# A change to a kernel

A Trainium2 kernel in Tile for eight cores. Each change is traced through the code before it is run; then its result is given, and at the end why.

## The inputs

From the reference program:

~~~python
kernel_name = 'mk_xattn_ffn_d1_seqx_r8_9e0a65'
~~~

The reference program's inputs, by name, type and shape, before any split over the cores:

~~~text
x: bfloat16 [32, 56, 256]
ctx_1024: bfloat16 [32, 1500, 128]
L0_xattn_Wq: bfloat16 [256, 256]
L0_xattn_bq: bfloat16 [256]
L0_xattn_Wk: bfloat16 [128, 256]
L0_xattn_bk: bfloat16 [256]
L0_xattn_Wv: bfloat16 [128, 256]
L0_xattn_bv: bfloat16 [256]
L0_xattn_Wkv_dca: bfloat16 [128, 512]
L0_xattn_bkv_dca: bfloat16 [512]
L0_xattn_qn_w: bfloat16 [16]
L0_xattn_qn_b: bfloat16 [16]
L0_xattn_kn_w: bfloat16 [16]
L0_xattn_kn_b: bfloat16 [16]
L0_xattn_kn_dca_w: bfloat16 [16]
L0_xattn_kn_dca_b: bfloat16 [16]
L0_xattn_Wo: bfloat16 [256, 256]
L0_xattn_bo: bfloat16 [256]
L0_ffn_Wr: bfloat16 [256, 32]
L0_ffn_Wg: bfloat16 [32, 256, 176]
L0_ffn_Wu: bfloat16 [32, 256, 176]
L0_ffn_Wd: bfloat16 [32, 176, 256]
L0_ffn_Wsg: bfloat16 [256, 704]
L0_ffn_Wsu: bfloat16 [256, 704]
L0_ffn_Wsd: bfloat16 [704, 256]
L0_ffn_Wse: bfloat16 [256, 1]
~~~

## The kernel

This version passes the check below. Parts that the changes do not touch are left out, as marked.

~~~python
import numpy as np
import contextlib
import ml_dtypes
import concourse.bass as bass
from concourse import mybir
BF = mybir.dt.bfloat16
F32 = mybir.dt.float32
AF = mybir.ActivationFunctionType
ALU = mybir.AluOpType
AX = mybir.AxisListType
ALL8 = ("core_a", "core_b", "hbm")
G8 = [list(range(8))]
# ... lines 13 to 18 left out
def bc(ap, axis, n):
    sh = list(ap.shape)
    sh[axis] = n
    return ap.broadcast_to(sh)
# ... lines 23 to 37 left out
    for hf in range(2):
# ... lines 39 to 48 left out
    for hf in range(2):
# ... lines 50 to 64 left out
def kernel(tc, ins, outs):
    nc = tc.nc
    V, S, T, P = nc.vector, nc.scalar, nc.tensor, nc.gpsimd
    ET = mybir.EngineType
    W = {k.replace("L0_xattn_", "").replace("L0_ffn_", ""): v for k, v in ins.items()}
# ... lines 70 to 75 left out
    with contextlib.ExitStack() as es:
        cp = es.enter_context(tc.tile_pool(name="cp", bufs=1))
        wp = es.enter_context(tc.tile_pool(name="wp", bufs=2))
        ps_s = es.enter_context(tc.tile_pool(name="ps_s", bufs=2, space=bass.MemoryType.PSUM))
        ps_z = es.enter_context(tc.tile_pool(name="ps_z", bufs=1, space=bass.MemoryType.PSUM))
# ... lines 81 to 83 left out
        def wps(shape, dt=F32):
            return ps_w.tile(shape, dt, tag="w", name="w")
        def bps_(shape, dt=F32):
            return ps_b.tile(shape, dt, tag="b", name="b")
# ... lines 88 to 114 left out
        warm = cp.tile([128, 512], BF, name="warm")
        V.memset(warm[:], 0.0)
        V.memset(xt[32:64], 0.0)
        V.memset(xt[96:128], 0.0)
        eps6 = cp.tile([128, 1], F32, name="eps6")
# ... lines 120 to 125 stand in the diff
        V.memset(eighth[:], 0.125)
        V.memset(yT[:, :, 1488:1536], 0.0)
        V.memset(yd[:], 0.0)
        Vball = cp.tile([128, 2, 12, 16, 32], BF, name="Vball")
        Vb = [Vball[:, i] for i in range(2)]
# ... lines 131 to 133 left out
        P.dma_start(out=Wcat[:, 0, :], in_=W["Wk"][:, :])
        P.dma_start(out=Wcat[:, 1, :], in_=W["Wv"][:, :])
        for a in range(2):
            nc.scalar.dma_start(out=xt[64 * a : 64 * a + 56], in_=xj[bass.ds(pid_a, 1), a].rearrange("o t i c -> (o t) i c"))
        def load_y(j):
            src = ctx[bass.ds(pid_s + 8 * j, 1), :, :].rearrange("a t c -> (a t) c")
            nc.sync.dma_start_transpose(out=yT[:, j, 0:1408], in_=src[0:1408, :])
            nc.sync.dma_start_transpose(out=yT[:, j, 1408:1488], in_=src[1404:1484, :])
        load_y(0)
        S.preload_act_table_set("natural_log_exp_and_others")
        for hf, nm in ((0, "bk"), (1, "bv")):
            b2 = W[nm][:].rearrange("(h two d) -> two h d", two=2, d=16)
            P.dma_start(out=braw[:, hf : hf + 1], in_=b2[0].unsqueeze(2))
        P.dma_start(out=C[:, 0:nfirst], in_=cst_d[:, 0:nfirst])
        P.dma_start(out=Wq_t[:], in_=W["Wq"][:, :].rearrange("(k p) n -> p k n", p=128))
        P.dma_start(out=rows[:, 0, :], in_=W["bq"][:].unsqueeze(0))
        vecs = ("qn_w", "qn_b", "kn_w", "kn_dca_w")
        for i in range(4):
            nc.sync.dma_start(out=nvec[:, i : i + 1], in_=bc(W[vecs[i]][:].unsqueeze(0).unsqueeze(2), 0, 8))
        load_y(1)
        pid_v = nc.vector.partition_id()
        def warmup(n):
            wt = ps_b.tile([128, 512], F32, tag="b", name="b")
            for _ in range(n):
                mm(wt[:], warm[:, 0:128], warm[:], True, True)
        warmup(9)
        def late_loads_1():
# ... lines 161 to 163 left out
            nc.sync.dma_start(out=rows[:, 2, :], in_=W["bkv_dca"][0:256].unsqueeze(0))
        def late_loads_2():
            load_y(2)
            nc.sync.dma_start(out=rows[:, 1, :], in_=W["bo"][:].unsqueeze(0))
            nc.sync.dma_start(out=Wo_t[:], in_=W["Wo"][:, :].rearrange("(k p) n -> p k n", p=128))
            for hf, nm in ((0, "bk"), (1, "bv")):
                b2 = W[nm][:].rearrange("(h two d) -> two h d", two=2, d=16)
                nc.sync.dma_start(out=braw[:, 4 + hf : 5 + hf], in_=b2[1].unsqueeze(2))
            bd = W["bkv_dca"][:].rearrange("(k p) -> p k", p=128)
            nc.sync.dma_start(out=braw[:, 6:8], in_=bd[:, 2:4])
        def late_loads_3():
            load_y(3)
            nc.sync.dma_start(out=C[:, nfirst:], in_=cst_d[:, nfirst:])
            nc.sync.dma_start(out=wl[:], in_=bc(wl_d[bass.ds(pid_s, 1), :], 0, 128))
# ... lines 178 to 192 left out
        def wk_prep(hf):
            h8 = slice(8 * hf, 8 * hf + 8)
            V.reduce_sum(wmean[:, h8], wc4[:, h8, 0, :], axis=AX.X)
            V.tensor_scalar(wmean[:, h8], wmean[:, h8], 1.0 / 16, None, op0=ALU.mult)
            V.tensor_tensor(WKm[:, h8], wc4[:, h8, 0, :], bc(wmean[:, h8].unsqueeze(2), 2, 16), ALU.subtract)
# ... lines 198 to 201 left out
        qmask = cp.tile([128, 4, 4], F32, name="qmask")
        st = cp.tile([128, 2, 6], F32, name="qst")
        mv = cp.tile([128, 2, 2], F32, name="qmv")
        rs = cp.tile([128, 2], F32, name="qrs")
        xln = cp.tile([128, 2, 256], BF, name="xln")
        xlT = cp.tile([128, 2, 2, 128], BF, name="xlT")
# ... lines 208 to 215 stand in the diff
            mm(bps[:], cc("cent"), braw[:, 0:2], True, True)
            V.tensor_copy(bT[:], bps[:])
        qn = cp.tile([128, 2, 16, 16], F32, name="qn")
        QB = [cp.tile([128, 2, 4, 4, 56], BF if m == 0 else F32, name="QB%d" % m) for m in range(2)]
        hmq = cp.tile([128, 2, 2, 16], F32, name="hmq")
        tqs = cp.tile([128, 2, 2, 2, 64], F32, name="tqs")
        nsq = cp.tile([128, 2, 2], F32, name="nsq")
        nmax = cp.tile([128, 1], F32, name="nmax")
        ffc = cp.tile([128, 1], F32, name="ffc")
        flag_i = cp.tile([1, 1], mybir.dt.int32, name="flag_i")
        def coefs():
# ... lines 227 to 237 stand in the diff
        def xl_transpose(J, alloc):
            tp = alloc([128, 2, 128], BF)
# ... lines 240 to 257 stand in the diff
            src = tqs[:, J, :, j0 % 2 : j0 % 2 + nj, 0:56]
            if eng is S:
# ... lines 260 to 281 stand in the diff
            kst[j] = dict(
                kc=wp.tile([128, 2, 1536], BF, tag="kc", name="kc"),
                sq=wp.tile([128, 2, 1536], BF, tag="sq", name="sq", bufs=1),
            )
        def k_unit(j, c, hf, evac, sqeng, kp=None, nt=4):
            if kp is None:
                kp = wps([128, 512])[:]
            k_mm(j, c, hf, kp, nt)
            k_post(j, c, hf, evac, sqeng, kp)
        def k_mm(j, c, hf, kp, nt=1):
# ... lines 292 to 295 left out
        def k_post(j, c, hf, evac, sqeng, kp):
            d = kst[j]
            cs = slice(512 * c, 512 * c + 512)
            kc, sq = d["kc"], d["sq"]
            if evac == "v":
                V.tensor_scalar(kc[:, hf, cs], kp, bT[:, hf : hf + 1], None, op0=ALU.add)
            else:
                S.activation(kc[:, hf, cs], kp, AF.Identity, bias=bT[:, hf : hf + 1])
            if sqeng == "p":
                P.tensor_tensor(sq[:, hf, cs], kc[:, hf, cs], kc[:, hf, cs], ALU.mult)
            elif sqeng == "v":
                V.tensor_tensor(sq[:, hf, cs], kc[:, hf, cs], kc[:, hf, cs], ALU.mult)
            else:
                S.activation(sq[:, hf, cs], kp, AF.Square, bias=bT[:, hf : hf + 1])
        def k_var(j, chunks, alloc=wps):
            d = kst[j]
            o_ = cols["blkv"][0]
            vp = alloc([128, 512])
            d["vp"] = vp
            for hf in range(2):
                for n_, c in enumerate(chunks):
                    mm(vp[32 * n_ : 32 * n_ + 32, :], C[:, o_ + 32 * hf : o_ + 32 * hf + 32], d["sq"][:, hf, 512 * c : 512 * c + 512], hf == 0, hf == 1)
        def k_rstd(j, chunks):
# ... lines 319 to 323 left out
            S.activation(lnv[0:r], d["vp"][0:r], AF.Ln, bias=eps6[0:r, :])
            S.activation(rstd[0:r], lnv[0:r], AF.Exp, scale=-0.5)
        def k_rep(j, chunks):
            d = kst[j]
            d["rep"] = wp.tile([128, 2, 1536], BF, tag="rep", name="rep", bufs=1)
            for n_, c in enumerate(chunks):
                for hf in range(2):
                    src = d["rstd"][32 * n_ + 8 * hf : 32 * n_ + 8 * hf + 8, :]
                    nc.sync.dma_start(out=d["rep"][:, hf, 512 * c : 512 * c + 512], in_=bc(src.unsqueeze(1), 1, 16))
        def kn_alloc(j):
            kst[j]["kn"] = wp.tile([128, 2, 1536], BF, tag="kn", name="kn")
        def k_mul(j, c, hf, eng):
# ... lines 336 to 339 left out
            eng.tensor_tensor(d["kn"][:, hf, cs], d["kc"][:, hf, cs], d["rep"][:, hf, cs], ALU.mult)
        def v_unit(j, u, eng="v", nt=4):
            vb = Vb[j % 2]
            t = 2 * u
            vp = wps([128, 2, 256])
# ... lines 345 to 349 left out
            if t < 10:
                if eng == "v":
                    V.tensor_copy(vb[:, t : t + 2, :, 0:16], vv)
                else:
                    S.activation(vb[:, t : t + 2, :, 0:16], vv, AF.Copy)
            else:
                V.tensor_copy(vb[:, t, :, 0:16], vv[:, 0])
                V.tensor_scalar(vb[:, t + 1, :, 0:16], vv[:, 1], csc[:, 1:2], None, op0=ALU.mult)
        def vinit(i, lo, hi):
            P.memset(Vb[i][:, lo:hi, :, 16:32], 1.0)
        def vinit_last(i):
            P.tensor_copy(Vb[i][:, 11, :, 16:32], bc(bc(csc[:, 1:2].unsqueeze(2), 1, 16), 2, 16))
        stile, ptile, ztile = {}, {}, {}
        def qk(j, t, shift=None):
            s = sps([128, 2, 512])
            stile[j, t] = s
            if shift:
                for rg in range(2):
                    mm(s[:, rg, 0:448], shift[0], shift[1 + rg], True, False)
            kn = kst[j]["kn"]
            for hf in range(2):
                for rg in range(2):
                    r = slice(64 * rg, 64 * rg + 64)
                    mm(s[:, rg, 224 * hf : 224 * hf + 224], kn[r, hf, 128 * t : 128 * t + 128], QB[0][r, hf, j].rearrange("p a b -> p (a b)"), not shift, True)
# ... lines 374 to 380 stand in the diff
                ztile[j] = ps_z.tile([128, 4, 56], F32, tag="z", name="z")
            z = ztile[j]
            for i in range(4):
                rg, hf = i // 2, i % 2
                for g in range(4):
                    mm(z[32 * g : 32 * g + 32, i, :], vb[:, t, hf * 8 + rg * 4 + g, :], p[:, rg, 224 * hf + 56 * g : 224 * hf + 56 * g + 56], t == 0 and i == 0, t == 11)
        vd = cp.tile([128, 16, 32], F32, name="vd")
        kd = cp.tile([128, 16, 16], F32, name="kd")
        hmd = cp.tile([128, 2, 16], F32, name="hmd")
        ydT = cp.tile([128, 128], BF, name="ydT")
        kdT = cp.tile([128, 2, 128], F32, name="kdT")
        pd = cp.tile([128, 2, 448], F32, name="pd")
        def dca_prep():
            yp_ = bps_([128, 128], BF)
            T.transpose(yp_[:], yd[:], ident)
            V.tensor_copy(ydT[:], yp_[:])
            P.memset(vd[:, :, 16:32], 1.0)
            yield
            kv = bps_([128, 2, 256])
# ... lines 400 to 417 stand in the diff
                    mm(sd[32 * j : 32 * j + 32, 224 * hf : 224 * hf + 224], kdT[r, hf, 32 * j : 32 * j + 32], QB[1][r, hf, j].rearrange("p a b -> p (a b)"), True, True)
            return sd
        def dca_pv(z, j):
            r = slice(32 * j, 32 * j + 16)
            for i in range(4):
                rg, hf = i // 2, i % 2
                for g in range(4):
                    mm(z[32 * g : 32 * g + 32, i, :], vd[r, hf * 8 + rg * 4 + g, :], pd[r, rg, 224 * hf + 56 * g : 224 * hf + 56 * g + 56], True, True)
# ... lines 426 to 428 left out
        def startup():
            k_alloc(0)
            kp = [wps([128, 512]) for _ in range(2)]
# ... lines 432 to 434 left out
            V.bn_aggr(mv[:, 0], st[:, 0])
            P.tensor_copy(identf[:], ident)
            S.activation(rs[:, 0:1], mv[:, 0, 1:2], AF.Ln, bias=eps5[:])
            S.activation(rs[:, 0:1], rs[:, 0:1], AF.Exp, scale=-0.5)
            V.tensor_scalar(xln[:, 0, :], xt[:, 0, :], mv[:, 0, 0:1], rs[:, 0:1], op0=ALU.subtract, op1=ALU.mult)
            k_mm(0, 0, 0, kp[0][:])
            k_mm(0, 0, 1, kp[1][:])
            warmup(3)
            bps = ps_z.tile([128, 2], F32, tag="z", name="z")
            bias_cols(bps)
            xl_transpose(0, bps_)
# ... lines 446 to 452 stand in the diff
            k_var(0, (0,), lambda sh: ps_z.tile(sh, F32, tag="z", name="z"))
            k_post(0, 1, 0, "a", "p", kp2[:, 0, :])
            k_post(0, 1, 1, "a", "p", kp2[:, 1, :])
            kp3 = [wps([128, 512]) for _ in range(2)]
            for hf in range(2):
                k_mm(0, 2, hf, kp3[hf][:])
            warmup(3)
            next(q0)
            k_rstd(0, (0,))
            q_coefs()
            next(q0)
# ... lines 464 to 467 left out
            for hf in range(2):
                mm(rp[:, hf, :], C[0:32, o_ + 128 * hf : o_ + 128 * hf + 128], kst[0]["rstd"][0:32, :], True, True)
            for h4 in range(4):
                build_q(0, 0, 1, h4, V if h4 < 2 else S)
            for hf in range(2):
# ... lines 473 to 478 stand in the diff
            V.tensor_copy(csc[:], C[:, cols["scol"][0] : cols["scol"][0] + 3])
            vinit_last(0)
            for h4 in range(4):
                build_q(0, 1, 1, h4, P)
            P.memset(zs[:, :, :, 56:64], 1.0)
            P.memset(zs[:, :, :, 120:128], 1.0)
# ... lines 485 to 488 left out
        def chain(*gs):
            for g in gs:
                yield from g
        def q1_steps():
            V.tensor_scalar(xln[:, 1, :], xt[:, 1, :], mv[:, 1, 0:1], rs[:, 1:2], op0=ALU.subtract, op1=ALU.mult)
            yield
# ... lines 495 to 507 stand in the diff
                T.transpose(zt[:, i].rearrange("p a b -> p (a b)"), zsrc[:, i, :], identf[:])
            rd = wp.tile([128, 4, 4], F32, tag="rd", name="rd")
            V.reciprocal(rd[:], zt[:, :, :, 16])
            V.tensor_tensor(
                dst.rearrange("p (hf rg g d) -> p rg hf g d", hf=2, rg=2, g=4),
                zt[:, :, :, 0:16].rearrange("p (rg hf) g d -> p rg hf g d", rg=2),
                bc(rd[:].rearrange("p (rg hf) g -> p rg hf g", rg=2).unsqueeze(4), 4, 16),
# ... lines 515 to 524 stand in the diff
            for a in range(2):
                zd = bps_([128, 4, 56])
                dca_pv(zd, 2 * J + a)
                V.tensor_copy(zs[:, 1, :, 64 * a : 64 * a + 56], zd[:])
                yield
            normalise(zs[:, 1], cxd[:, J, :], bps_)
            yield
        def bias_steps():
            bvf = cp.tile([128, 2], F32, name="bvf")
            V.tensor_tensor(bvf[:], braw[:, 4:6], braw[:, 6:8], ALU.add)
            bvs = cp.tile([128, 2, 2], BF, name="bvs")
            V.tensor_copy(bvs[:, 0, :], bvf[:])
            V.tensor_tensor(bvs[:, 1, :], bvf[:], bvs[:, 0, :], ALU.subtract)
            yield
            bops = bps_([128, 256])
            for i in range(2):
                for k in range(2):
                    T.matmul(bops[:], bc(bvs[:, i, k : k + 1], 1, 128), Wo_t[:, k, :], start=(k == 0 and i == 0), stop=False)
            T.matmul(bops[:], onesr[0:1, :], rows[:, 1, :], start=False, stop=True)
            V.tensor_tensor(xBf[:], bc(bops[:].unsqueeze(1), 1, 2), xt[:], ALU.add)
            yield
        def wlo_steps():
            V.tensor_copy(wlf[:], wl[:])
            for r in range(8):
                V.scalar_tensor_tensor(wlo[:, r, :], cc("same"), wlf[:, r : r + 1], cc("cross"), op0=ALU.mult, op1=ALU.add)
                if r % 2:
                    yield
# ... lines 552 to 556 left out
        sgate = cp.tile([128, 2], F32, name="sgate")
# ... lines 558 to 566 left out
        am = cp.tile([88, 2, 128], BF, name="am")
# ... lines 568 to 574 left out
        def post(J, alloc):
            cf = wp.tile([128, 256], F32, tag="cf", name="cf", bufs=1)
            normalise(zs[:, 0], cf[:], alloc)
            V.tensor_tensor(cf[:], cf[:], cxd[:, J, :], ALU.add)
            cs_ = wp.tile([128, 2, 256], BF, tag="cs", name="cs", bufs=1)
            V.tensor_copy(cs_[:, 0], cf[:])
            V.tensor_tensor(cs_[:, 1], cf[:], cs_[:, 0], ALU.subtract)
            yield
            yield
            ct = alloc([128, 4, 128], BF)
            for k in range(4):
                T.transpose(ct[:, k, :], cs_[:, k // 2, 128 * (k % 2) : 128 * (k % 2) + 128], ident)
            cT = wp.tile([128, 4, 128], BF, tag="cT", name="cT", bufs=1)
            V.tensor_copy(cT[:], ct[:])
            yield
            ap_ = alloc([128, 256])
            for k in range(4):
                T.matmul(ap_[:], cT[:, k, :], Wo_t[:, k % 2, :], start=(k == 0), stop=(k == 3))
            V.tensor_tensor(x1[:, J, :], ap_[:], xBf[:, J, :], ALU.add)
            st2 = wp.tile([128, 6], F32, tag="st2", name="st2")
            mv2 = wp.tile([128, 2], F32, tag="mv2", name="mv2")
            V.bn_stats(st2[:], x1[:, J, :])
# ... lines 597 to 604 stand in the diff
            ht = alloc([128, 2, 128], BF)
            for k in range(2):
                T.transpose(ht[:, k, :], hb[:, J, 128 * k : 128 * k + 128], ident)
            V.tensor_copy(hTall[:, J], ht[:])
            V.tensor_tensor(hl[:], hf32[:], hb[:, J, 0:256], ALU.subtract)
            yield
        def gate(lcol, J, scale):
            e1 = wp.tile([128, 1], F32, tag="e1", name="e1")
            V.tensor_scalar(e1[:], lcol, -80.0, None, op0=ALU.max)
            S.activation(e1[:], e1[:], AF.Exp, scale=-1.0)
            V.tensor_scalar(e1[:], e1[:], 1.0, 1.0 / scale, op0=ALU.add, op1=ALU.mult)
            V.reciprocal(sgate[:, J : J + 1], e1[:])
        def choose(J, alloc):
            ht = alloc([128, 2, 128], BF)
            for k in range(2):
                T.transpose(ht[:, k, :], hl[:, 128 * k : 128 * k + 128], ident)
            V.tensor_copy(hlT[:], ht[:])
            yield
            lp = alloc([128, 33])
            for k in range(2):
                T.matmul(lp[:], hTall[:, J, k, :], Wr_t[:, k, :], start=(k == 0), stop=False)
            for k in range(2):
                T.matmul(lp[:], hlT[:, k, :], Wr_t[:, k, :], start=False, stop=(k == 1))
            lg = wp.tile([128, 33], F32, tag="lg", name="lg")
            V.tensor_copy(lg[:], lp[:])
            m8 = wp.tile([128, 8], F32, tag="m8", name="m8")
            V.max(m8[:], lg[:, 0:32])
            V.tensor_scalar(hb[:, J, 256:288], lg[:, 0:32], m8[:, 3:4], csc[:, 2:3], op0=ALU.is_ge, op1=ALU.mult)
            with tc.collective(replica_groups=G8, shared_outs=[ev[:]], sems=1) as cl:
                (rsem,) = cl.sems
                cl.remote_dma_broadcast_einops(ev[:], hb[:, J, :], remote_sem=rsem, repeat="R p f -> S p R f")
                cl.wait_inc(rsem, 16, acquire=[ev[:]])
            yield
            nm = wp.tile([128, 2], F32, tag="nm", name="nm")
            V.tensor_scalar(nm[:, 0:1], m8[:, 0:1], -1.0, None, op0=ALU.mult)
            e_ = wp.tile([128, 32], F32, tag="e_", name="e_")
            S.activation(e_[:], lg[:, 0:32], AF.Exp, bias=nm[:, 0:1])
            if J == 0:
                gate(lg[:, 32:33], 0, 0.5)
            yield
            V.tensor_tensor(e_[:], e_[:], hb[:, J, 256:288], ALU.mult)
            V.reduce_sum(nm[:, 1:2], e_[:], axis=AX.X)
            V.tensor_scalar(nm[:, 1:2], nm[:, 1:2], 0.5, None, op0=ALU.max)
            V.reciprocal(nm[:, 1:2], nm[:, 1:2])
            V.tensor_scalar(wfull[:], e_[:], nm[:, 1:2], None, op0=ALU.mult)
            yield
        def route(J, alloc):
# ... lines 652 to 657 left out
            V.tensor_scalar(ng[:], mo[:, 0:8, :], -4096.0, 4096.0, op0=ALU.mult, op1=ALU.add)
            yield
            pp = alloc([128, 8, 4])
            mm(pp[:], cc("tri"), mo[:, 0:8, :], True, False)
            for r in range(8):
                mm(pp[:, 0 : r + 1, :], cc("cross"), bc(mo[:, r : r + 1, :], 1, r + 1), False, r == 7 and J == 0)
                if r < 7:
                    mm(pp[:, r + 1 : 8, :], cc("samecross"), bc(mo[:, r : r + 1, :], 1, 7 - r), False, False)
            if J:
                mm(pp[:], cc("onesv"), bc(mo[:, 8:9, :], 1, 8), False, True)
            V.tensor_tensor(ng[:], ng[:], pp[:], ALU.add)
            sel = wp.tile([128, 32, 32], BF, tag="sel", name="sel", bufs=1)
            V.tensor_tensor(sel[:], bc(ng[:].rearrange("p a b -> p (a b)").unsqueeze(2), 2, 32), bc(cc("iota").unsqueeze(1), 1, 32), ALU.is_equal)
            yield
            pt = alloc([32, 2, 128])
# ... lines 673 to 680 left out
            for k in range(2):
                xp = alloc([128, 128])
# ... lines 683 to 686 left out
            if J == 0:
                bt = wp.tile([128, 32], F32, tag="bt", name="bt")
                V.reduce_sum(bt[:], mk.rearrange("p r e -> p e r"), axis=AX.X)
                V.tensor_copy(base[:], bt[:])
                cn = alloc([128, 32])
                mm(cn[:], cc("onesv"), base[:], True, True)
                mn = wp.tile([1, 1], F32, tag="mn", name="mn")
                V.tensor_reduce(mn[:], cn[0:1, :], axis=AX.X, op=ALU.min)
# ... lines 695 to 708 stand in the diff
            for q in range(2):
                wb = alloc([128, 4, 128])
                for k in range(4):
                    mm(wb[:, k, :], exm[:, 128 * (4 * q + k) : 128 * (4 * q + k) + 128], pw[:, 1, :], True, True)
                wbs = wp.tile([128, 4, 128], F32, tag="wbs", name="wbs", bufs=1)
                S.activation(wbs[:].rearrange("p a b -> p (a b)"), wb[:].rearrange("p a b -> p (a b)"), AF.Copy)
                yield
                pb = alloc([128, 4, 128])
                for k in range(4):
                    mm(pb[:, k, :], exm[:, 128 * (4 * q + k) : 128 * (4 * q + k) + 128], pw[:, 0, :], True, True)
                V.scalar_tensor_tensor(CT[:, 4 * q : 4 * q + 4, :], pb[:], csc[:, 0:1], wbs[:], op0=ALU.is_equal, op1=ALU.mult)
                yield
        def experts(J, alloc):
            gu = alloc([88, 2, 2, 128])
            for f in range(2):
                for i, w_ in enumerate((Wg, Wu)):
# ... lines 725 to 731 stand in the diff
                for e in range(4):
                    mm(yp[32 * e : 32 * e + 32, :], am[:, f, 32 * e : 32 * e + 32], Wd[:, e, f, :], f == 0, f == 1)
            V.tensor_scalar(ye[:], yp[:], 0.5, None, op0=ALU.mult)
            with tc.collective(replica_groups=G8, shared_outs=[yall[:]], sems=1) as cl:
                (rsem,) = cl.sems
                cl.remote_dma_broadcast_einops(yall[:], ye[:], remote_sem=rsem, repeat="R p f -> S p R f")
                cl.wait_inc(rsem, 16, acquire=[yall[:]])
            yield
        def combine(J, alloc):
            cpz = alloc([128, 256])
            for k in range(8):
                T.matmul(cpz[:], CT[:, k, :], yall[:, k, :], start=(k == 0), stop=(k == 7))
            V.tensor_tensor(x1[:, J, :], cpz[:], x1[:, J, :], ALU.add)
            yield
        def shared_mm(J, f0, nf, gu):
            for i, w_ in enumerate((Wsg, Wsu)):
# ... lines 748 to 755 stand in the diff
                T.matmul(sp[:], act[:, J, f, :], Wsd[:, f, :], start=(f == 0), stop=(f == 7))
            V.scalar_tensor_tensor(fin[:, J, :], sp[:], sgate[:, J : J + 1], x1[:, J, :], op0=ALU.mult, op1=ALU.add)
        oj = out[:, :, :].rearrange("(i a r) t c -> a i t r c", r=8, a=2)
        def put_out(J):
            with tc.collective(replica_groups=G8, shared_outs=[fall[:, J]], sems=1) as cl:
                (rsem,) = cl.sems
                cl.remote_dma_broadcast_einops(fall[:, J], fin[:, J, :], remote_sem=rsem, repeat="R p f -> S p R f")
                cl.wait_inc(rsem, 16, acquire=[fall[:, J]])
            for a in range(2):
                nc.sync.dma_start(out=oj[a, J], in_=fall[64 * a : 64 * a + 56, J])
        def shared_steps(J, alloc):
# ... lines 767 to 776 stand in the diff
                input_ln(J)
                xl_transpose(J, bps_)
                for _ in q_path(J, bps_):
                    pass
                for m in range(2):
                    for h4 in range(4):
                        build_q(m, 2 * J, 2, h4, V)
# ... lines 784 to 787 left out
            def col_max(src, nj):
                tm = bps_([112, 4, 128])
                for c in range(4):
                    T.transpose(tm[:, c, :], src[:, 112 * c : 112 * c + 112], identf[:])
                if nj == 1:
                    V.reduce_max(m_[0:112, :, 0], tm[:], axis=AX.X)
                else:
                    V.reduce_max(m_[0:112], tm[:].rearrange("p c (j k) -> p c j k", j=4)[:, :, :, 0:16], axis=AX.X)
            def diag_neg(rg, j):
                for c in range(4):
# ... lines 798 to 804 stand in the diff
                sh = wps([128, 448])
                for j in range(4):
                    mm(sh[32 * j : 32 * j + 32, :], ones_b[0:112, 0:32], diag_neg(j % 2, j), True, True)
                V.tensor_tensor(mx[:], mx[:], sh[:], ALU.add)
                S.activation(pd[:, rg, :], mx[:], AF.Exp)
            for J in range(2):
                for _ in dca_out(J):
                    pass
            for j in range(4):
                k_alloc(j)
                for c in range(3):
                    for hf in range(2):
                        k_unit(j, c, hf, "v", "v", nt=1)
                k_var(j, (0, 1, 2))
                k_rstd(j, (0, 1, 2))
                k_rep(j, (0, 1, 2))
                for c in range(3):
                    for hf in range(2):
                        k_mul(j, c, hf, V)
                for u in range(6):
                    v_unit(j, u, nt=1)
                mx2 = [scr(), scr()]
                for t in range(12):
                    qk(j, t)
                    for rg in range(2):
                        if t == 0:
                            V.tensor_copy(mx2[rg][:], stile[j, t][:, rg, 0:448])
                        else:
                            V.tensor_tensor(mx2[rg][:], mx2[rg][:], stile[j, t][:, rg, 0:448], ALU.max)
                dms = []
                for rg in range(2):
                    col_max(mx2[rg], 1)
                    dms.append(diag_neg(rg, 0))
# ... lines 838 to 843 left out
                    yield j // 2
        def run(*gs):
            for g in gs:
                for _ in g:
                    pass
# ... lines 849 to 888 stand in the diff
            if i + 1 < 48:
                qk(*tiles[i + 1])
            if t == 0 and j:
                pv(j - 1, 11)
                take_z(j - 1)
            elif t == 2:
                pv(j, 0)
                pv(j, 1)
            elif t > 2:
# ... lines 898 to 929 stand in the diff
        rare = nc.values_load(flag3[0:1, 0:1], engines=every, min_val=0, max_val=1)
        with tc.If(rare > 0):
            unsafe = nc.values_load(flag_i[0:1, 0:1], engines=every, min_val=0, max_val=1)
            with tc.If(unsafe > 0):
                for J in slow_attention():
                    run(post(J, wps))
                    if J == 0:
                        run(choose(0, wps), route(0, wps), cmat(wps), experts(0, wps), combine(0, wps))
                    else:
# ... lines 939 to 948 stand in the diff
            with tc.If(more > 0):
                run(choose(1, wps), route(1, wps), cmat(wps), experts(1, wps), combine(1, wps))
                shared_down(1, wps)
                put_out(1)
~~~

## The check

Each version is built for the chip and then run in the instruction-level simulator with its race detector on. The run must end, and the outputs must be finite and agree with the reference within bounds. A version can fail by a data race, a semaphore race, a deadlock, NaN or inf, wrong values, a read of memory that it has not written, or a refusal by the build. The simulator fills memory that was never written with NaN and refuses most reads of bytes that still belong to an earlier tile. Tile gives a tile its slot at its first write; tiles of one tag take their slots in the order in which the code first writes them, while other ready work may be reordered; a deadlock over slots is found when the kernel is built. The race detector takes semaphore waits and drains, with what follows from them, as order. Queue order serves between TensorE's matmuls and transposes, except in the row-tile case below; on another engine it does not order a compute instruction's write after an earlier compute instruction's read, whatever the distance. It also counts as data races, when nothing orders them, two engines on one PSUM bank and 32-partition quadrant, reads included; two matmuls from different row tiles of one tiling mode into one bank and quadrant; and two Pool instructions in which different Q7 cores both read or both write the same 16 partitions, the cores being counted from each operand's start partition. A wait on an engine's compute instruction covers its earlier compute instructions. Most reads of SBUF or PSUM bytes last written under another tensor's name are refused, padding included.

## Change 1, to the kernel above

~~~diff
--- before.py
+++ after.py
@@ -120,6 +120,8 @@
         V.memset(eps6[:], 1e-6)
         eps5 = cp.tile([128, 1], F32, name="eps5")
         V.memset(eps5[:], 1e-5)
+        mhalf = cp.tile([128, 1], F32, name="mhalf")
+        V.memset(mhalf[:], -0.5)
         onesr = cp.tile([1, 128], BF, name="onesr")
         V.memset(onesr[:], 1.0)
         eighth = cp.tile([128, 128], F32, name="eighth")
@@ -208,8 +210,8 @@
         def input_ln(i, norm=True):
             V.bn_stats(st[:, i], xt[:, i, :])
             V.bn_aggr(mv[:, i], st[:, i])
-            S.activation(rs[:, i : i + 1], mv[:, i, 1:2], AF.Ln, bias=eps5[:])
-            S.activation(rs[:, i : i + 1], rs[:, i : i + 1], AF.Exp, scale=-0.5)
+            P.tensor_scalar(rs[:, i : i + 1], mv[:, i, 1:2], 1e-5, None, op0=ALU.add)
+            P.tensor_tensor(rs[:, i : i + 1], rs[:, i : i + 1], mhalf[:], ALU.pow)
             if norm:
                 V.tensor_scalar(xln[:, i, :], xt[:, i, :], mv[:, i, 0:1], rs[:, i : i + 1], op0=ALU.subtract, op1=ALU.mult)
         def bias_cols(bps):
@@ -227,11 +229,13 @@
             V.scalar_tensor_tensor(nsq[:], qab[:], 16.0 / BOUND_SQ, qab[:], op0=ALU.mult, op1=ALU.mult)
             for _ in range(2):
                 V.tensor_tensor(nsq[:, 0], nsq[:, 0], nsq[:, 0], ALU.mult)
+        def coefs_max():
             nps = bps_([128, 4])
             mm(nps[:], eighth[:], nsq[:].rearrange("p a b -> p (a b)"), True, True)
             V.reduce_max(nmax[:], nps[:], axis=AX.X)
             V.tensor_scalar(ffc[:], nmax[:], 1.0, None, op0=ALU.is_lt)
             V.tensor_scalar(flag_i[:], nmax[0:1], 1.0, None, op0=ALU.is_ge)
+            V.tensor_scalar(qmask[:], qmask[:], ffc[:, 0:1], None, op0=ALU.mult)
         def q_coefs():
             V.scalar_tensor_tensor(qab[:], bc(nvec[:, 0:2].unsqueeze(2), 2, 2), 0.25, bc(nvec[:, 2:4].unsqueeze(1), 1, 2), op0=ALU.mult, op1=ALU.mult)
             V.tensor_tensor(qmask[:], bc(qab[:].rearrange("p i m -> p (i m)").unsqueeze(2), 2, 4), bc(cc("m4").unsqueeze(1), 1, 4), ALU.mult)
@@ -240,18 +244,24 @@
             for k in range(2):
                 T.transpose(tp[:, k, :], xln[:, J, 128 * k : 128 * k + 128], ident)
             V.tensor_copy(xlT[:, J], tp[:])
-        def head_ln_1(dst, src, mm_, n):
+        def head_ln_1(dst, src, mm_, n, fast):
             V.reduce_sum(mm_[:, 0], src, axis=AX.X)
-            V.tensor_scalar(mm_[:, 0], mm_[:, 0], 1.0 / 16, None, op0=ALU.mult)
-            V.tensor_tensor(dst, src, bc(mm_[:, 0].unsqueeze(2), 2, 16), ALU.subtract)
+            V.scalar_tensor_tensor(dst, bc(mm_[:, 0].unsqueeze(2), 2, 16), -1.0 / 16, src, op0=ALU.mult, op1=ALU.add)
             sq = wp.tile([128, n, 16], F32, tag="hsq", name="hsq", bufs=1)
-            S.activation(sq[:], dst, AF.Square)
+            if fast:
+                S.activation(sq[:], dst, AF.Square)
+            else:
+                P.tensor_tensor(sq[:], dst, dst, ALU.mult)
             return sq
-        def head_ln_2(dst, mm_, sq):
+        def head_ln_2(dst, mm_, sq, fast):
             vv = mm_[:, 1]
             V.reduce_sum(vv, sq[:], axis=AX.X)
+            if not fast:
+                yield
             S.activation(vv, vv, AF.Ln, bias=eps6[:], scale=1.0 / 16)
             S.activation(vv, vv, AF.Exp, scale=-0.5)
+            if not fast:
+                yield
             V.tensor_tensor(dst, dst, bc(vv.unsqueeze(2), 2, 16), ALU.mult)
         def build_q(m, j0, nj, h4, eng):
             J = j0 // 2
@@ -260,22 +270,24 @@
                 S.activation(QB[m][:, :, j0 : j0 + nj, h4, :], src, AF.Identity, bias=qmask[:, 2 + m, h4 : h4 + 1], scale=qmask[:, m, h4 : h4 + 1])
                 return
             eng.tensor_scalar(QB[m][:, :, j0 : j0 + nj, h4, :], src, qmask[:, m, h4 : h4 + 1], qmask[:, 2 + m, h4 : h4 + 1], op0=ALU.mult, op1=ALU.add)
-        def q_path(J, alloc):
+        def q_path(J, alloc, fast=False):
             qps = alloc([128, 16, 16])
             q2 = qps[:].rearrange("p a b -> p (a b)")
             for k in range(2):
                 mm(q2, xlT[:, J, k, :], Wq_t[:, k, :], k == 0, False)
             mm(q2, onesr[0:1, :], rows[:, 0, :], False, True)
-            sq = head_ln_1(qn[:, J], qps[:], hmq[:, J], 16)
-            yield
-            head_ln_2(qn[:, J], hmq[:, J], sq)
-            yield
-            if J:
-                yield
+            sq = head_ln_1(qn[:, J], qps[:], hmq[:, J], 16, fast)
+            yield
+            yield from head_ln_2(qn[:, J], hmq[:, J], sq, fast)
+            yield
             tq = alloc([128, 2, 128])
             for k in range(2):
                 T.transpose(tq[:, k, :], qn[:, J, 8 * k : 8 * k + 8, :].rearrange("p a b -> p (a b)"), identf[:])
-            S.activation(tqs[:, J].rearrange("p k a t -> p k (a t)"), tq[:], AF.Copy)
+            dst = tqs[:, J].rearrange("p k a t -> p k (a t)")
+            if fast:
+                S.activation(dst, tq[:], AF.Copy)
+            else:
+                V.tensor_copy(dst, tq[:])
             yield
         kst = {}
         def k_alloc(j):
@@ -374,7 +386,7 @@
         def ex(j, t, guard=True):
             p = wp.tile([128, 2, 448], BF, tag="p", name="p", bufs=4)
             ptile[j, t] = p
-            S.activation(p[:], stile[j, t][:, :, 0:448], AF.Exp, scale=ffc[:, 0:1] if guard else 1.0)
+            S.activation(p[:], stile[j, t][:, :, 0:448], AF.Exp, scale=ffc[:, 0:1] if guard and j == 0 else 1.0)
         def pv(j, t):
             vb, p = Vb[j % 2], ptile[j, t]
             if t == 0:
@@ -400,18 +412,17 @@
             mm(kv[:], ydT[:], Wcat[:, 2:4, :], True, False)
             mm(kv[:, 0, :], onesr[0:1, 0:128], rows[:, 2, :], False, True)
             V.tensor_copy(vd[:, :, 0:16], kv[:, 1, :].rearrange("p (h d) -> p h d", d=16))
-            sq_ = head_ln_1(kd[:], kv[:, 0, :].rearrange("p (h d) -> p h d", d=16), hmd, 16)
-            yield
-            head_ln_2(kd[:], hmd, sq_)
-            yield
+            sq_ = head_ln_1(kd[:], kv[:, 0, :].rearrange("p (h d) -> p h d", d=16), hmd, 16, False)
+            yield
+            yield from head_ln_2(kd[:], hmd, sq_, False)
             yield
             kt = bps_([128, 2, 128])
             for k in range(2):
                 T.transpose(kt[:, k, :], kd[:, 8 * k : 8 * k + 8, :].rearrange("p a b -> p (a b)"), identf[:])
             V.tensor_copy(kdT[:], kt[:])
             yield
-        def dca_qk(rg):
-            sd = bps_([128, 448])
+        def dca_qk(rg, alloc):
+            sd = alloc([128, 448])
             r = slice(64 * rg, 64 * rg + 64)
             for j in range(4):
                 for hf in range(2):
@@ -446,7 +457,7 @@
             k_post(0, 0, 0, "a", "a", kp[0][:])
             kp2 = sps([128, 2, 512])
             k_mm(0, 1, 0, kp2[:, 0, :])
-            q0 = q_path(0, bps_)
+            q0 = q_path(0, bps_, True)
             k_post(0, 0, 1, "v", "v", kp[1][:])
             next(q0)
             k_mm(0, 1, 1, kp2[:, 1, :])
@@ -473,6 +484,7 @@
                 V.tensor_tensor(kst[0]["kn"][:, hf, 0:512], kst[0]["kc"][:, hf, 0:512], rp[:, hf, :], ALU.mult)
             k_post(0, 2, 0, "a", "p", kp3[0][:])
             qk(0, 0)
+            coefs_max()
             k_post(0, 2, 1, "v", "v", kp3[1][:])
             P.tensor_copy(WVm[:], wc4[:, :, 1, :])
             vinit(0, 4, 11)
@@ -495,13 +507,11 @@
             xl_transpose(1, bps_)
             yield
             yield from q_path(1, bps_)
-            for h4 in range(4):
-                build_q(0, 2, 2, h4, P)
-            for h4 in range(4):
-                build_q(1, 0, 2, h4, P)
-            for h4 in range(4):
-                build_q(1, 2, 2, h4, P)
-            yield
+            for m, j0 in ((0, 2), (1, 0), (1, 2)):
+                for h4 in range(4):
+                    build_q(m, j0, 2, h4, P)
+                    if h4 % 2:
+                        yield
         def normalise(zsrc, dst, alloc):
             zt = alloc([128, 4, 4, 32])
             for i in range(4):
@@ -515,10 +525,13 @@
                 ALU.mult,
             )
         def dca_rest():
-            for rg in range(2):
-                sd = dca_qk(rg)
-                S.activation(pd[:, rg, :], sd[:], AF.Exp, scale=ffc[:, 0:1])
-                yield
+            sd0 = dca_qk(0, bps_)
+            yield
+            S.activation(pd[:, 0, :], sd0[:], AF.Exp)
+            sd1 = dca_qk(1, wps)
+            yield
+            S.activation(pd[:, 1, :], sd1[:], AF.Exp)
+            yield
             for J in range(2):
                 yield from dca_out(J)
         def dca_out(J):
@@ -597,8 +610,8 @@
             V.bn_aggr(mv2[:], st2[:])
             yield
             r2 = wp.tile([128, 1], F32, tag="r2", name="r2")
-            S.activation(r2[:], mv2[:, 1:2], AF.Ln, bias=eps5[:])
-            S.activation(r2[:], r2[:], AF.Exp, scale=-0.5)
+            P.tensor_scalar(r2[:], mv2[:, 1:2], 1e-5, None, op0=ALU.add)
+            P.tensor_tensor(r2[:], r2[:], mhalf[:], ALU.pow)
             V.tensor_scalar(hb[:, J, 0:256], x1[:, J, :], mv2[:, 0:1], r2[:, 0:1], op0=ALU.subtract, op1=ALU.mult)
             V.tensor_scalar(hf32[:], x1[:, J, :], mv2[:, 0:1], r2[:, 0:1], op0=ALU.subtract, op1=ALU.mult)
             yield
@@ -695,14 +708,11 @@
                 V.tensor_scalar(flag2[:], mn[:], 32.0, None, op0=ALU.is_lt)
                 V.tensor_tensor(flag3[:], flag2[:], flag_i[:], ALU.max)
                 yield
-        def glu(dst, gp, up, silu):
+        def glu(dst, gp, up):
             n = gp.shape[-1]
             th = wp.tile([88, 512], F32, tag="th", name="th", bufs=2)
-            if silu:
-                S.activation(th[:, 0:n], gp, AF.Silu)
-            else:
-                S.activation(th[:, 0:n], gp, AF.Tanh, scale=0.5)
-                V.scalar_tensor_tensor(th[:, 0:n], th[:, 0:n], 1.0, gp, op0=ALU.add, op1=ALU.mult)
+            S.activation(th[:, 0:n], gp, AF.Tanh, scale=0.5)
+            V.scalar_tensor_tensor(th[:, 0:n], th[:, 0:n], 1.0, gp, op0=ALU.add, op1=ALU.mult)
             V.tensor_tensor(dst, th[:, 0:n], up, ALU.mult)
         def cmat(alloc):
             exm = cc("expand", 32)
@@ -725,7 +735,7 @@
                     for e in range(4):
                         for k in range(2):
                             mm(gu[:, i, f, 32 * e : 32 * e + 32], w_[:, e, k, 88 * f : 88 * f + 88], xeT[:, k, 32 * e : 32 * e + 32], k == 0 and e == 0 and i == 0 and f == 0, k == 1)
-            glu(am[:].rearrange("p a b -> p (a b)"), gu[:, 0].rearrange("p a b -> p (a b)"), gu[:, 1].rearrange("p a b -> p (a b)"), False)
+            glu(am[:].rearrange("p a b -> p (a b)"), gu[:, 0].rearrange("p a b -> p (a b)"), gu[:, 1].rearrange("p a b -> p (a b)"))
             yield
             yp = alloc([128, 256])
             for f in range(2):
@@ -748,8 +758,8 @@
                 for f in range(nf):
                     for k in range(2):
                         mm(gu[0:88, i, 128 * f : 128 * f + 128], w_[:, k, 88 * (f0 + f) : 88 * (f0 + f) + 88], hTall[:, J, k, :], k == 0 and f == 0 and (i == 0 or nf == 4), k == 1)
-        def shared_glu(J, f0, nf, gu, silu):
-            glu(act[:, J, f0 : f0 + nf, :].rearrange("p a b -> p (a b)"), gu[0:88, 0, 0 : 128 * nf], gu[0:88, 1, 0 : 128 * nf], silu)
+        def shared_glu(J, f0, nf, gu):
+            glu(act[:, J, f0 : f0 + nf, :].rearrange("p a b -> p (a b)"), gu[0:88, 0, 0 : 128 * nf], gu[0:88, 1, 0 : 128 * nf])
         def shared_down(J, alloc):
             sp = alloc([128, 256])
             for f in range(8):
@@ -767,10 +777,11 @@
             for f0 in range(0, 8, 2):
                 gu = alloc([88, 2, 256])
                 shared_mm(J, f0, 2, gu)
-                shared_glu(J, f0, 2, gu, False)
+                shared_glu(J, f0, 2, gu)
                 yield
         def slow_attention():
             kst.clear()
+            q_coefs()
             ones_b = cp.tile([128, 128], BF, name="ones_b")
             P.memset(ones_b[:], 1.0)
             for J in range(2):
@@ -798,7 +809,7 @@
                     V.tensor_scalar(dm[0:112, rg, c, :], ident[0:112, 0:112], m_[0:112, c, j : j + 1], -1.0, op0=ALU.mult, op1=ALU.mult)
                 return dm[0:112, rg].rearrange("p a b -> p (a b)")
             for rg in range(2):
-                sd = dca_qk(rg)
+                sd = dca_qk(rg, bps_)
                 mx = scr()
                 V.tensor_copy(mx[:], sd[:])
                 col_max(mx, 4)
@@ -849,40 +860,46 @@
         sched = {}
         def at(i, f, *a):
             sched.setdefault(i, []).append((f, a))
+        units = [(c, hf) for c in range(3) for hf in range(2)]
         at(0, v_unit, 0, 0)
-        at(0, input_ln, 1, False)
         at(0, k_var, 0, (1, 2))
-        at(0, k_rstd, 0, (1, 2))
-        at(0, k_rep, 0, (1, 2))
+        at(1, k_rstd, 0, (1, 2))
+        at(1, k_rep, 0, (1, 2))
         at(1, late_loads_1)
         at(1, v_unit, 0, 1)
         for u in range(4):
             at(2 + 2 * (u // 2), k_mul, 0, 1 + u // 2, u % 2, V)
-        for u, i in ((2, 2), (3, 5), (4, 7), (5, 9)):
+        for u, i in ((2, 4), (3, 6), (4, 8), (5, 10)):
             at(i, v_unit, 0, u)
         at(2, vinit, 1, 0, 11)
         at(2, vinit_last, 1)
-        units = [(c, hf) for c in range(3) for hf in range(2)]
+        at(2, input_ln, 1, False)
+        at(1, k_alloc, 1)
+        for (c, hf), i in zip(units, (1, 2, 3, 3, 5, 6)):
+            at(i, k_unit, 1, c, hf, "v", "p")
         for j in range(1, 4):
             b0 = 12 * (j - 1)
-            at(0 if j == 1 else b0 - 6, k_alloc, j)
+            if j > 1:
+                at(b0 - 5, k_alloc, j)
             for u, (c, hf) in enumerate(units):
-                at(u if j == 1 else b0 - 6 + 2 * u, k_unit, j, c, hf, "vvavva"[u], "p" if j > 1 else "pvpvpv"[u])
-                at(b0 + 9 + 2 * u, v_unit, j, u)
-                at(b0 + 10 + c, k_mul, j, c, hf, P if (c, hf) in ((1, 1), (2, 1)) else V)
-            b1_ = b0 + 6
-            at(b1_, k_var, j, (0, 1, 2))
-            at(b1_ + 1, k_rstd, j, (0, 1, 2))
-            at(b1_ + 1, k_rep, j, (0, 1, 2))
+                if j > 1:
+                    at(b0 - 5 + 2 * u, k_unit, j, c, hf, "v", "p")
+                at(b0 + 12 + 2 * u, v_unit, j, u)
+                at(b0 + 10 + c, k_mul, j, c, hf, V)
+            at(b0 + 7, k_var, j, (0, 1, 2))
+            at(b0 + 8, k_rstd, j, (0, 1, 2))
+            at(b0 + 8, k_rep, j, (0, 1, 2))
         at(2, late_loads_2)
         at(5, late_loads_3)
         at(9, late_loads_4)
-        at(32, lambda: S.preload_act_table_set("exp_and_others"))
+        at(33, lambda: S.preload_act_table_set("exp_and_others"))
         def idle(n):
             for _ in range(n):
                 yield
-        b1 = chain(q1_steps(), dca_prep(), bias_steps(), wlo_steps(), dca_rest())
-        b2 = chain(post(0, bps_), choose(0, bps_), shared_steps(0, bps_), route(0, bps_), cmat(bps_), experts(0, bps_), idle(3), combine(0, bps_))
+        b1 = chain(q1_steps(), dca_rest())
+        b1b = chain(dca_prep(), bias_steps(), wlo_steps())
+        b2 = chain(post(0, bps_), choose(0, bps_), route(0, bps_), cmat(bps_), experts(0, bps_), idle(3), combine(0, bps_))
+        b3 = shared_steps(0, wps)
         tiles = [(j, t) for j in range(4) for t in range(12)]
         for i, (j, t) in enumerate(tiles):
             ex(j, t)
@@ -898,32 +915,35 @@
                 pv(j, t - 1)
             for f, a in sched.get(i, []):
                 f(*a)
-            if i >= 2 and next(b1, "end") == "end" and i >= 26:
+            if 3 <= i < 26:
+                next(b1, None)
+                if i % 2 or i > 22:
+                    next(b1b, None)
+            elif i == 26:
+                run(b1, b1b)
+            if i >= 26:
                 next(b2, None)
+            if i >= 35 and i % 2:
+                next(b3, None)
         pv(3, 11)
-        for _ in b1:
-            pass
-        S.preload_act_table_set("natural_log_exp_and_others")
         take_z(3)
         c1 = post(1, wps)
         for _ in c1:
             next(b2, None)
-        for _ in b2:
-            pass
+        run(b2, b3)
         shared_down(0, bps_)
         put_out(0)
         lps = wps([128, 1])
         for k in range(2):
             mm(lps[:], hTall[:, 1, k, :], Wr_t[:, k, 32:33], k == 0, k == 1)
-        gate(lps[:], 1, 1.0)
-        S.preload_act_table_set("silu_and_others")
+        gate(lps[:], 1, 0.5)
         gus = []
         for q in range(2):
             gu = sps([128, 2, 512])
             shared_mm(1, 4 * q, 4, gu)
             gus.append(gu)
         for q in range(2):
-            shared_glu(1, 4 * q, 4, gus[q], True)
+            shared_glu(1, 4 * q, 4, gus[q])
         shared_down(1, wps)
         put_out(1)
         every = [ET.PE, ET.Activation, ET.DVE, ET.Pool, ET.SP]
@@ -939,10 +959,8 @@
                         lps = wps([128, 1])
                         for k in range(2):
                             mm(lps[:], hTall[:, 1, k, :], Wr_t[:, k, 32:33], k == 0, k == 1)
-                        gate(lps[:], 1, 1.0)
+                        gate(lps[:], 1, 0.5)
                     run(shared_steps(J, wps))
-                    if J == 1:
-                        V.tensor_scalar(sgate[:, 1:2], sgate[:, 1:2], 0.5, None, op0=ALU.mult)
                     shared_down(J, wps)
                     put_out(J)
             more = nc.values_load(flag2[0:1, 0:1], engines=every, min_val=0, max_val=1)
~~~

### Trace

1. Hunks in order.
- `mhalf` is a new [128,1] fp32 tile, filled by `V.memset`.
- `input_ln` moves from ScalarE Ln/Exp to Pool add and `pow`.
- `coefs` is split; `coefs_max` also scales `qmask` by `ffc`.
- `head_ln_1`/`head_ln_2` and `q_path` gain `fast`, more yields and a Pool square into tag `hsq` (bufs=1).
- `ex` guards only j == 0.
- `dca_qk` takes an allocator; `dca_rest` puts `sd0` in tag b and `sd1` in tag w, each read one step later.
- Startup passes `True` and calls `coefs_max()` after `qk(0, 0)`.
- `q1_steps` spreads `build_q`; `post` uses `pow`.
- `glu` loses Silu; gate scale becomes 0.5.
- `slow_attention` calls `q_coefs()`.
- The schedule, `b1`/`b1b`/`b2`/`b3` and the table preloads change.

2. Are the Pool operands legal? `P.tensor_scalar(rs[:, i : i + 1], mv[:, i, 1:2], 1e-5, ...)` reads and writes SBUF only, and `mhalf` is memset on all 128 partitions before use. In `post`, `mv2` and `r2` are SBUF too. The square `P.tensor_tensor(sq[:], dst, dst, ALU.mult)` reads `dst`, which is `qn` or `kd`, both `cp` tiles in SBUF. GpSimd's ban on PSUM is respected. All start at partition 0, so each Q7 core keeps its own 16 partitions. Whether Pool takes `pow` the Trainium skill does not say; this leaves a small build risk.

3. Does the new mean subtraction hold? `V.scalar_tensor_tensor(dst, bc(mm_[:, 0]...), -1.0 / 16, src, mult, add)` gives src − sum/16. `mm_` is SBUF and `src` PSUM, so there is one PSUM tensor input, which the Trainium skill's PSUM page allows. Shapes are [128,16,16] on all three. The value equals the old two-step form.

4. Is `kdT` written before `dca_rest` reads it, now that `dca_prep` is in another generator? `b1` from i=3: xln 3, transpose 4, `head_ln_1` 5, reduce 6, Ln/Exp 7, multiply 8, `tqs` 9, six `build_q` steps 10 to 15, `dca_qk(0)` at 16. `b1b` runs on odd i: yd transpose 3, kv 5, reduce 7, Ln/Exp 9, multiply 11, `kdT` 13. So 13 precedes 16, and `vd` (3 and 5) precedes `dca_pv` at 19. `QB[1]` is finished at 15. The rest of `b1b`: `bvf` 15, `xBf` 17, `wlo` 19, 21, 23, 24. `dca_out` fills 19 to 24. Everything is done before `b2` starts at 26. The loads at `rows[:, 2]` (i=1), `braw`/`Wo_t` (i=2) and `wl` (i=5) precede their readers. The loads for `yd` and the second half of `Wcat` are in left-out lines.

5. Can tag `hsq`, one slot, deadlock? At i=5 `q_path` writes hsq#1 and then `dca_prep` wants hsq#2, while the reader of hsq#1, `V.reduce_sum(vv, sq[:], ...)`, comes at i=6. That reader needs only the Pool square of hsq#1 and `hmq`. Nothing from hsq#2 feeds it. Work on VectorE, the reader among it, may pass the blocked Pool write, so the slot is freed; no cycle.

6. Same question for PSUM. `sd0` (tag b) is written at 16, and `S.activation(pd[:, 0, :], sd0[:], AF.Exp)` is at 17, before `bops` takes tag b in the same iteration, because `next(b1, None)` precedes `next(b1b, None)`. No `b1b` step falls at 16, so no b tile comes between. `sd1` (tag w) is written at 17 and read at 18, after `v_unit(1, 3)` asks for a w slot. By data the reader waits on nothing but `sd1`, and startup already holds two w tiles at once. Each `sd` is one row group in its own bank-sized tile, 448 fp32.

7. Are K and V still produced in time?
- j=0: `k_var` at 0 and `k_rstd` at 1, first in that list, so `vp` is read before later w tiles. `k_mul` chunk 1 at 2, needed by `qk(0,4)` at 3; chunk 2 at 4, needed at 7. `v_unit` at 0, 1, 4, 6, 8, 10 against `pv(0,4)` at 5, `pv(0,6)` at 7, `pv(0,8)` at 9, `pv(0,10)` at 11. All precede.
- j=1: k units 1 to 6, `k_var` 7, `k_rstd`/`k_rep` 8, `k_mul` 10, 11, 12; `qk(1,0)` is issued at 11. `v_unit(1,0)` at 12 with `pv(1,0)` at 14; the last at 22 with `pv(1,10)` at 23.
- j=3: k units 19 to 29, `k_var` 31, `k_rstd` 32, `k_mul` 34; `qk(3,0)` at 35.

8. Slots for these tiles: `sq` has one slot; at 7 `k_var(1)` is appended before the first `k_unit(2)`, so the old reader precedes the new writer. `kc` for j=2 begins at 7, after `k_mul(0)` ended at 4. `kn` for j=2 begins at 22, after `qk(0,11)` at 10. `rep` for j=2 is written at 20, after its readers at 12. `Vb[0]` is rewritten at 24, after `pv(0,11)` at 12. None crosses.

9. Is dropping the guard for j > 0 right? `coefs_max` multiplies all of `qmask`, scale and bias, by `ffc`. Only `build_q(0, 0, 1, ...)` precedes it, and that feeds j=0, which keeps `scale=ffc`. `build_q(0, 1, 1, h4, P)` and all later ones read the masked values, so an unsafe case gives exp(0). `slow_attention` restores `qmask` through `q_coefs()`. `nsq` must be written before `coefs_max`; the call of `coefs()` is in left-out lines, so its place cannot be seen. That it precedes `qk(0, 0)` remains unproved.

10. `glu` now always gives 2·silu·up. `gate(..., 0.5)` gives e1 = 2(1+exp(−l)), so `sgate` is half a sigmoid, and the product is exact. The fallback drops its extra 0.5 on `sgate` and also uses 0.5 in `gate`: consistent. `th` is [88,512] and n=512 fits.

11. Tail: `hTall[:, 0]` is written at i=31 (post steps 26 to 31); `b3` reads it at 35, 37, 39, 41. `post(0)` normalises `zs[:, 0]` at 26, after `take_z(1)` at 24 and before `take_z(2)` at 36. `run(b2, b3)` completes both before `shared_down(0, bps_)`. `input_ln(1)` at 2 precedes xln at 3. The exp set is preloaded at 33, after the last Ln at 32; `post` now needs none, and Tanh and Exp share that set per the Trainium skill's ScalarE page.

12. No printed line yields a fault. The riskiest new access is `dca_qk`'s read of `kdT` from a separate generator; `V.tensor_copy(kdT[:], kt[:])` at i=13, before i=16, closes it. The remaining risks are the unseen `coefs()` call, the unseen `yd` load, and Pool `pow`. The forecast is a pass.

Verdict before the run: it passes the check (chance of passing: 77 in 100).

### Result

The version passed the check.

## Why change 1 passed

A near version read memory that it had not written, or went out of bounds:

~~~text
concourse.bass_interp.WorkerFailure: Worker process crashed during simulation: 1 (exit code 1), 2 (exit code 1), 3 (exit code 1), 4 (exit code 1), 5 (exit code 1), 6 (exit code 1), 7 (exit code 1), 8 (exit code 1)
Worker 1 raised RuntimeError: Attempt to read data for sbuf tensor hTall_332 (id: 74) accessed memory that's uninitialized
(The other workers' errors are in this exception's `raised`, and on stderr.)
~~~

From that version to this one:

~~~diff
--- before.py
+++ after.py
@@ -897,5 +897,6 @@
             for _ in range(n):
                 yield
-        b1 = chain(q1_steps(), dca_prep(), bias_steps(), wlo_steps(), dca_rest())
+        b1 = chain(q1_steps(), dca_rest())
+        b1b = chain(dca_prep(), bias_steps(), wlo_steps())
         b2 = chain(post(0, bps_), choose(0, bps_), route(0, bps_), cmat(bps_), experts(0, bps_), idle(3), combine(0, bps_))
         b3 = shared_steps(0, wps)
@@ -915,11 +916,15 @@
             for f, a in sched.get(i, []):
                 f(*a)
-            if i >= 3 and next(b1, "end") == "end" and i >= 26:
+            if 3 <= i < 26:
+                next(b1, None)
+                if i % 2 or i > 22:
+                    next(b1b, None)
+            elif i == 26:
+                run(b1, b1b)
+            if i >= 26:
                 next(b2, None)
-            if i >= 34 and i % 2:
+            if i >= 35 and i % 2:
                 next(b3, None)
         pv(3, 11)
-        for _ in b1:
-            pass
         take_z(3)
         c1 = post(1, wps)
~~~

The deciding order is between `V.tensor_copy(hTall[:, J], ht[:])` in `post(0)` and the read of `hTall[:, J, k, :]` in `shared_mm`, first reached through `next(b3, None)` at i = 35.

In this version `elif i == 26: run(b1, b1b)` finishes the background work, and `if i >= 26: next(b2, None)` starts `post(0)` there. The copy is its sixth step, so i = 31, before 35.

The near version put the work of `b1` and `b1b` in one `b1` chain and let `b2` move only when `next(b1, "end") == "end"`. The printed yields count 13 for `q1_steps`, 6 for `dca_prep`, 2 for `bias_steps`, 4 for `wlo_steps` and 9 for `dca_rest`: 34, used at i = 3 to 36. `b2` therefore begins no earlier than 37 and the copy falls at 42, while `b3`, gated only by `i >= 34 and i % 2`, reads at 35. The message names exactly this tensor: `hTall_332` "accessed memory that's uninitialized". The change of 34 to 35 is inert, since `i % 2` already excludes 34.

The rule is the checker's: bytes never written may not be read by a plain matmul, as here. Generator order fixes which comes first in the code.

The trace in hindsight. Step 11 decided it: the `hTall[:, 0]` write at 31 against reads from 35. The start of `b2` at 26 does not rest on step 4's count, since `run(b1, b1b)` finishes both there. 

Step 12 named `kdT` (13 against 16) as the riskiest access; that order holds, with three steps to spare against four for `hTall`, but it was `hTall` that the near version broke.

Step 9 left the call of `coefs()` open, step 4 the `yd` and `Wcat` loads, step 2 Pool `pow`. The pass settles all three for the checker; `pow` on a chip is not run. Step 4's count for `wlo_steps` also leaves aside the lines omitted after it.

To carry over. When background work is split into generators advanced by a loop index, count the yields of each chain and check that the producer's step index precedes the first step of every consumer gated only by that index.
